# A change to a kernel

A Trainium2 kernel in raw Bass. Each change is traced through the code before it is run; then its result is given, and at the end why.

## The inputs

The reference program's inputs, by name, type and shape:

~~~text
x: float32 [2, 1024, 256]
ctx_1024: float32 [2, 77, 256]
mask_Bx1xS2_if1: int32 [2, 1, 77]
L0_attn_w_attn: float32 [256, 768]
L0_attn_b_attn: float32 [768]
L0_attn_w_proj: float32 [256, 256]
L0_attn_b_proj: float32 [256]
L0_xattn_Wq: float32 [256, 256]
L0_xattn_bq: float32 [256]
L0_xattn_Wk: float32 [256, 256]
L0_xattn_bk: float32 [256]
L0_xattn_Wv: float32 [256, 256]
L0_xattn_bv: float32 [256]
L0_xattn_Wo: float32 [256, 256]
L0_xattn_bo: float32 [256]
L0_ffn_centroids: float32 [8, 256]
L0_ffn_ln_g: float32 [8, 256]
L0_ffn_ln_b: float32 [8, 256]
L0_ffn_w1: float32 [8, 1024, 256]
L0_ffn_b1: float32 [8, 1024]
L0_ffn_w2: float32 [8, 256, 1024]
L0_ffn_b2: float32 [8, 256]
L1_attn_W_qkv: float32 [256, 3072]
L1_attn_b_qkv: float32 [3072]
L1_attn_W_out: float32 [1024, 256]
L1_attn_b_out: float32 [256]
L1_xattn_w_q: float32 [256, 256]
L1_xattn_b_q: float32 [256]
L1_xattn_w_k: float32 [256, 256]
L1_xattn_b_k: float32 [256]
L1_xattn_w_v: float32 [256, 256]
L1_xattn_b_v: float32 [256]
L1_xattn_w_o: float32 [256, 256]
L1_xattn_b_o: float32 [256]
L1_ffn_ln1_w: float32 [256]
L1_ffn_ln2_w: float32 [256]
L1_ffn_wq: float32 [256, 256]
L1_ffn_wk: float32 [256, 256]
L1_ffn_wv: float32 [256, 256]
L1_ffn_wo: float32 [256, 256]
L1_ffn_gate_w: float32 [8, 256]
L1_ffn_w1: float32 [8, 512, 256]
L1_ffn_w2: float32 [8, 256, 512]
L1_ffn_w3: float32 [8, 512, 256]
~~~

## The kernel

This version passes the check below. Parts that the changes do not touch are left out, as marked.

~~~python
import numpy as np
import concourse.bass as bass
from concourse import mybir
from contextlib import ExitStack
F32 = mybir.dt.float32
BF16 = mybir.dt.bfloat16
I32 = mybir.dt.int32
ALU = mybir.AluOpType
ACT = mybir.ActivationFunctionType
AX = mybir.AxisListType
B, S, D = 2, 1024, 256
T = B * S
P = 128
NT = T // P
KD = D // P
C = 256
NC = T // C
CT = C // P
SC = 77
HEADS = 16
E = 8
R = 256
# ... lines 23 to 49 left out
def in_stages(step):
    for c in range(NC + 2):
        step(chunk(c), chunk(c - 1), chunk(c - 2))
# ... lines 53 to 58 stand in the diff
class ResidualBias:
    def __init__(self, st, G, bias):
        self.X, self.bias = G["X"], bias
        self.rows, self.loaded = st.sb("bias", [P, 1, D]), st.sem("bias_loaded")
    def load(self, pool):
        pool.dma_start(self.rows[:, 0, :], self.bias.partition_broadcast(P)).then_inc(self.loaded, 16)
# ... lines 65 to 68 left out
class Stage:
    def __init__(self, nc, name):
        self.nc, self.name, self.ctx, self.sems = nc, name, ExitStack(), []
# ... lines 72 to 78 left out
    def sb(self, name, shape, dt=F32):
        return self.ctx.enter_context(self.nc.sbuf_tensor(f"{self.name}_{name}", shape, dt))
    def ps(self, name, shape, dt=F32):
        return self.ctx.enter_context(self.nc.psum_tensor(f"{self.name}_{name}", shape, dt))
    def sem(self, name):
        self.sems.append(self.nc.alloc_semaphore(name=f"{self.name}_{name}"))
        return self.sems[-1]
# ... lines 86 to 88 left out
    def __init__(self, nc, G, tag, *, wo=None, wf=None, bf=None, fscale=None, wv=None, bv=None, gate=None, ln2=None,
                 rope=False):
        self.nc, self.G, self.tag, self.given = nc, G, tag, dict(wo=wo, wf=wf, bf=bf, fscale=fscale, wv=wv, bv=bv,
                                                                 gate=gate, ln2=ln2)
        self.loaded, self.n, self.rope = G["weights_loaded"][tag], 0, rope
        self.has = {name for name, w in self.given.items() if w is not None}
        self.kf = wo.shape[0] // P if wo is not None else 0
        self.v_cols = wv.shape[1] if wv is not None else 0
    def __enter__(self):
        self.home = Stage(self.nc, self.tag + "w")
        sb, given = self.home.sb, self.given
# ... lines 100 to 125 left out
    def load(self, eng):
        for dst, src in self.loads:
            eng.dma_start(dst, src).then_inc(self.loaded, 16)
class ContextParts:
    def __init__(self, home, NL):
        W = B * SC
        self.keys = [home.sb(f"keys{l}", [P, KD, 3, W], BF16) for l in range(NL)]
        self.mask = home.sb("mask", [1, HEADS // 2, W], BF16)
        self.stored, self.n = home.sem("stored"), 16 * (NL * KD + 1)
class ContextWeights:
    def __init__(self, nc, G, ctxT, mask, layers):
        self.nc, self.loaded, self.given = nc, G["weights_loaded"]["c"], (ctxT, mask, layers)
    def __enter__(self):
        self.home = Stage(self.nc, "cw")
        sb, (ctxT, mask, layers) = self.home.sb, self.given
        W, NL = B * SC, len(layers)
# ... lines 142 to 153 left out
    def load(self, eng):
        for dst, src in self.loads:
            eng.dma_start(dst, src).then_inc(self.loaded, 16)
def setup_stage(nc, G, x, context):
    with Stage(nc, "init") as st:
        filled, shaped, done = st.sem("filled"), st.sem("shaped"), st.sem("done")
        mS = st.sb("maskS", [P, P])
        mT = st.sb("maskT", [P, P])
# ... lines 162 to 167 left out
        with st.block() as block:
# ... lines 169 to 193 left out
            def _(dve):
                dve.wait_ge(shaped, 5)
                dve.tensor_copy(G["identb"][:], G["ident"][:])
                dve.tensor_copy(G["maskS"][:], mS[:])
                dve.tensor_copy(G["maskT"][:], mT[:]).then_inc(done, 1)
# ... lines 199 to 202 left out
                for n, name in enumerate(whole_numbers):
                    dve.wait_ge(counted, n + 1)
# ... lines 205 to 211 stand in the diff
    v_parts = max(1, v_cols // 512)
    n_rows_units = CT * v_parts if v_cols else (CT if "gate" in has else 0)
    NU = n_units + n_rot + n_rows_units
    SETS = [list(range(s, min(s + 4, n_units))) for s in range(0, n_units, 4)]
    NS = len(SETS)
    USET = len(SETS[0]) if SETS else 0
    RP = 4 if NU >= 4 else 2
    assert 2 * NU % RP == 0 and (NS <= 1 or NS % 2 == 0)
    passes = 1 if norm in ("ln", "rms") else 2
# ... lines 221 to 227 stand in the diff
        if rope:
# ... lines 229 to 244 left out
        if NS and wide is None:
# ... lines 246 to 260 stand in the diff
        xn_ready, turned, xT_ready = st.sem("xn_ready"), st.sem("turned"), st.sem("xT_ready")
# ... lines 262 to 266 left out
        f_out = [st.sem(f"f_stored{p}") for p in range(2)]
        v_out = [st.sem(f"v_stored{p}") for p in range(2)]
        if rows_out is not None:
            z = xn if norm == "rms" else [st.sb(f"z{p}", [P, CT, D]) for p in range(2)]
# ... lines 271 to 283 left out
        store_per_use = 16 if wide is not None else 16 * USET
# ... lines 285 to 303 left out
        def store_values(eng, piece):
            c, p, r = piece
            if v_cols:
                eng.wait_ge(dve_free, (c + 1) * sum(dve_frees))
                dst, src = values_store(piece)
                eng.dma_start(dst, src).then_inc(v_out[p], 16)
        def store_last(eng, which):
            if which == 0 and v_cols:
                eng.wait_ge(dve_free, NC * sum(dve_frees))
                dst, src = values_store(chunk(LAST))
                eng.dma_start(dst, src).then_inc(last_out, 16)
# ... lines 315 to 321 stand in the diff
                    eng.wait_ge(f_out[p], (NC // 2 - (last and p == LAST % 2)) * max(1, NS) * store_per_use)
                if v_cols:
                    eng.wait_ge(v_out[p], (NC // 2 - (last and p == LAST % 2)) * 16)
        with st.block() as block:
            @block.sync
            def _(sp):
# ... lines 328 to 336 stand in the diff
                        for dst, src, sem in later_loads:
# ... lines 338 to 352 left out
                elif rows_out is not None:
                    c, p, r = chunk(LAST)
                    sp.wait_ge(xn_ready if norm == "rms" else z_ready, NC)
                    sp.dma_start(rows_out[c * C:(c + 1) * C, :].rearrange("(t p) d -> p t d", p=P), z[p][:]
                                 ).then_inc(last_out, 16)
# ... lines 358 to 364 stand in the diff
                    def step(front, back):
# ... lines 366 to 368 left out
                        pool.wait_ge(xn_ready if norm == "rms" else z_ready, c + 1)
# ... lines 370 to 375 left out
                if wide is not None:
# ... lines 377 to 386 left out
                    for b in range(2):
                        pool.wait_ge(fb_out[b], NC * NS // 2 * 16)
                    return
                def step(front, middle, back):
                    if back and back[0] < LAST:
# ... lines 392 to 397 stand in the diff
            def _(pe):
# ... lines 399 to 692 left out
def context_stage(nc, G, tag, weights, kept, next_weights, outs, mask_out):
    W = B * SC
    NL = len(outs)
    HG = HEADS // 4
    with Stage(nc, tag) as st:
        cT, mi, wks, wvs, bks, bvs = weights.cT, weights.mi, weights.wks, weights.wvs, weights.bks, weights.bvs
        loaded, n_loads = weights.loaded, weights.n
        f, r = st.sb("f", [P, KD, W]), st.sb("r", [P, KD, W])
        parts, mb, stored = kept.keys, kept.mask, kept.stored
# ... lines 702 to 706 left out
        with st.block() as block:
            @block.gpsimd
            def _(pool):
# ... lines 710 to 715 stand in the diff
            @block.scalar
# ... lines 717 to 737 left out
            @block.vector
# ... lines 739 to 744 stand in the diff
                dve.tensor_scalar(mb[:], mf[0:1, :].unsqueeze(1).broadcast_to([1, 2 * HG, W]), -MASKED, MASKED,
                                  ALU.mult, ALU.add)
                for l in range(NL):
# ... lines 748 to 761 left out
                    for b in range(B):
                        dve.tensor_tensor(v[l][:, :, b, :, 0:16], psV[l][b][0:SC, 0:D].rearrange("p (g h r) -> p g h r", r=16, h=4),
# ... lines 764 to 771 stand in the diff
    loads = []
    for kind, parts in enumerate((CROSS_MAIN, CROSS_REST)):
        for s, (_, part) in enumerate(parts):
# ... lines 775 to 778 left out
    if mask is not None:
        for e in range(2):
# ... lines 781 to 787 stand in the diff
    scale = float(hd) ** -0.5
    MAX_ROW = CROSS_MAX + masked
# ... lines 790 to 804 left out
    def slots_of(n):
        if n >= NP:
# ... lines 807 to 817 stand in the diff
        psC = [st.ps(f"cols{i}", [P, 512]) for i in range(3)]
        psO = st.ps("out", [P, 512])
        ones_set = [st.sem(f"ones_set{p}") for p in range(4)]
        main_ld = [st.sem(f"main_loaded{p}") for p in range(4)]
        rest_ld = [st.sem(f"rest_loaded{p}") for p in range(4)]
# ... lines 823 to 826 left out
# ... lines 827 to 833 stand in the diff
            src = q[:, g % B, 64 * (g // B):64 * (g // B + 1)].rearrange("i (e r m) t -> e i r (m t)", e=2, m=2)
            for s, (part, _) in enumerate((CROSS_MAIN, CROSS_REST)[kind]):
# ... lines 836 to 838 left out
        def load(eng, g, kind):
            for dst, src in loads_of(g, kind):
                eng.dma_start(dst, src).then_inc((main_ld, rest_ld)[kind][g % 4], 16)
# ... lines 842 to 845 left out
        with st.block() as block:
            @block.sync
            def _(sp):
                def place(g):
                    p = g % 4
                    sp.wait_ge(mt_done, g + 1)
                    for e in range(2):
                        for i in range(2):
                            row = 64 * e + MAX_ROW + i
# ... lines 855 to 882 stand in the diff
                late_bias.load(pool)
                for g in range(NG - 1):
# ... lines 885 to 892 left out
            def _(pe):
# ... lines 894 to 902 left out
# ... lines 903 to 910 stand in the diff
                            mm = pe.matmul(dst[:, e, t * SC:(t + 1) * SC], qs[p][ROWS_K[e], 0, m, w, t * P:(t + 1) * P],
                                           keys[ROWS_K[e], 0, g // B, m, g % B, :], start=True, stop=True)
# ... lines 913 to 924 left out
                def cols_pair(n):
# ... lines 926 to 932 stand in the diff
                        wait(pe, ex_done, 2 * n + e - 2)
                        pe.matmul(dst[e][0:SC, :], keys[MAIN_K[e], 0, g // B, m, g % B, :], qs[p][MAIN_K[e], 0, m, w, :],
# ... lines 935 to 938 left out
                def values(u):
# ... lines 940 to 942 left out
                    for h in range(H):
# ... lines 944 to 954 stand in the diff
# ... lines 955 to 958 left out
# ... lines 959 to 964 stand in the diff
# ... lines 965 to 971 left out
                act.wait_ge(o_done, 2 * NG)
                for dst, src in list(stores_of(NG - 1))[2:]:
                    act.dma_start(dst, src).then_inc(last_stored, 16)
# ... lines 975 to 982 stand in the diff
# ... lines 983 to 987 left out
                    dve.tensor_reduce(mx[g % 2][:, :, m, w, :], view, AX.X, ALU.max).then_inc(s_free, 1)
# ... lines 989 to 1017 left out
                for n in range(NP):
# ... lines 1019 to 1021 left out
                    elif n >= 3:
# ... lines 1023 to 1031 stand in the diff
    scale = float(hd) ** -0.5
# ... lines 1033 to 1037 left out
    VC = hd + 1
# ... lines 1039 to 1068 left out
    CUT = NPOS
# ... lines 1070 to 1072 left out
        first = stream(g)[len(steps[0]) + 4:] if g == 0 else stream(g)[CUT:]
# ... lines 1074 to 1076 left out
    def plan(g):
# ... lines 1078 to 1087 left out
        for some, costs in parts:
            work, time = np.cumsum([cost(s) for s in some]), np.cumsum(costs)
            due += [done + int(np.searchsorted(work, tm / time[-1] * work[-1] * (1 + 1e-9), side="right"))
                    for tm in time]
# ... lines 1092 to 1104 stand in the diff
        psR = [st.ps(f"rows{b}", [P, 2, 512]) for b in range(2)]
# ... lines 1106 to 1117 stand in the diff
        st_ready, ex_done, pv_done = st.sem("cols_ready"), st.sem("exp_done"), st.sem("pv_done")
        o_turned, o_done = st.sem("out_turned"), st.sem("out_done")
        stored = [st.sem(f"stored{p}") for p in range(3)]
        late_bias = ResidualBias(st, G, bias) if bias is not None else None
        def scores_loads(g, kind, which):
            p = g % 3
            x, t = ((q, qs), (k, ks))[which]
            for s, parts in enumerate((MAIN_PARTS, REST_PARTS)[kind]):
                for e in range(2):
                    rows = slice(64 * e + 16 * s, 64 * e + 16 * s + 16)
                    src = x[parts[which], g % B, 64 * (g // B) + 32 * e:64 * (g // B) + 32 * (e + 1)]
                    yield t[p][rows, kind].rearrange("r m a t -> r (m a t)"), src.rearrange("(r m) t -> r (m t)", m=2)
# ... lines 1130 to 1132 left out
        n_main = 2 * 2 * len(MAIN_PARTS)
        n_rest = n_main + 1
        def load_main(eng, g, which):
            for dst, src in scores_loads(g, 0, which):
                eng.dma_start(dst, src).then_inc(main_ld[3 if g == 1 else g % 3], 16)
        def load_rest(eng, g, which):
            for dst, src in scores_loads(g, 1, which):
                eng.dma_start(dst, src).then_inc(rest_ld[3 if g == 1 else g % 3], 16)
# ... lines 1141 to 1158 stand in the diff
                    for which in range(2):
                        load_rest(sp, g, which)
                def place(g, w):
                    p = g % 3
                    sp.wait_ge(mt_done, 2 * g + w + 1)
                    for m in range(2):
# ... lines 1165 to 1172 stand in the diff
                        place(g, 1)
# ... lines 1174 to 1177 left out
                    if g == 0:
# ... lines 1179 to 1195 stand in the diff
                    load_rest(pool, 1, which)
# ... lines 1197 to 1208 left out
            def _(pe):
# ... lines 1210 to 1278 left out
                def values(g, n):
# ... lines 1280 to 1290 left out
                    for h in range(H):
                        mm = pe.matmul(psO[32 * h:32 * h + VC, a:b], vs[p][:, i, h, :], pr[ug % RING][:, h, a:b],
# ... lines 1293 to 1300 stand in the diff
                for g in range(NG):
# ... lines 1302 to 1312 left out
                for n in range(NPER - LAG, NPER):
# ... lines 1314 to 1325 stand in the diff
                        at = g * NPER + n
# ... lines 1327 to 1332 left out
                act.wait_ge(o_done, 2 * NG)
                for dst, src in stores(NG - 1, (2, 3)):
# ... lines 1335 to 1350 stand in the diff
                    dve.tensor_reduce(mxw[w][:, a, hp, :, t % 4:t % 4 + 1], src[:, :, 0:n], AX.X, ALU.max
# ... lines 1352 to 1393 left out
                for g in range(NG):
# ... lines 1395 to 1408 left out
                    if turned_unit:
# ... lines 1410 to 1416 stand in the diff
    HQ = QT // 2
    scale = float(hd) ** -0.5
    ROWS = 2 * HQ
    RING = QT
# ... lines 1421 to 1428 stand in the diff
        vs = [st.sb(f"vs{p}", [P, QT, 2 * (hd + 1)]) for p in range(2)]
# ... lines 1430 to 1437 left out
        on = [st.sb(f"on{w}", [P, 512]) for w in range(2)]
# ... lines 1439 to 1442 left out
        psO = [st.ps(f"out{w}", [P, 512]) for w in range(2)]
        ld = [st.sem(f"loaded{p}") for p in range(2)]
        rld = [st.sem(f"rows_loaded{p}") for p in range(2)]
# ... lines 1446 to 1455 left out
        stored = [st.sem(f"stored{w}") for w in range(2)]
        late_bias = ResidualBias(st, G, bias)
        with st.block() as block:
            @block.sync
            def _(sp):
                def load_qk(front):
                    g, p, r = front
                    feats, cols = bass.ds(r * P, P), slice(p * S, (p + 1) * S)
                    sp.dma_start(kf[p][:], k[feats, cols]).then_inc(ld[p], 16)
                    sp.dma_start(qf[p][:], q[feats, cols]).then_inc(ld[p], 16)
# ... lines 1466 to 1473 stand in the diff
                                 v[bass.ds(r, 1), :, p * QT:(p + 1) * QT, :].rearrange("g p t x -> p (g t x)")
# ... lines 1475 to 1501 left out
                def step(front, back):
# ... lines 1503 to 1514 left out
                    for w in range(2):
# ... lines 1516 to 1529 left out
                        if later or w:
                            sums_from_rows(u - 1, 1 - w)
# ... lines 1532 to 1537 stand in the diff
                        store(u, 1, p, r)
                two_halves_peeled(sp, n_groups, step)
                for w in range(2):
                    sp.wait_ge(stored[w], 16 * n_groups)
# ... lines 1542 to 1776 left out
def moe_stage(nc, G, tag, K, rows, sums, table_of_weights, *, F, w1, w2, w3=None, b1=None, b2=None, g=None, b=None, reload=None,
              prefetch=None):
    R = PIECE[K]
# ... lines 1780 to 1784 left out
    RT = R // P
# ... lines 1786 to 1801 left out
        first = st.sb("first", [P, NT])
        oh = st.sb("onehot", [P, E, KN], BF16)
        before = st.sb("earlier", [P, 1 + E * KN])
# ... lines 1805 to 1848 left out
        d_ready, y_ready = st.sem("down_ready"), st.sem("y_ready")
        stored = [st.sem(f"stored{p}") for p in range(2)]
        n_ld = 16 * (3 + RT if affine else 3)
# ... lines 1852 to 2123 left out
def decoder(nc, A, out):
    G = {"cos": A["cos"], "sin": A["sin"]}
    Q16 = nc.dram_tensor("q16_scratch", (3, B, D, S), BF16, kind="Internal").ap()
    K16 = nc.dram_tensor("k16_scratch", (3, B, D, S), BF16, kind="Internal").ap()
    V16 = nc.dram_tensor("v16_scratch", (HEADS // 4, 2 * B, P, 4, 4 * 17), F32, kind="Internal").ap()
# ... lines 2129 to 2133 left out
    OA = nc.dram_tensor("attn_scratch", (D, T), F32, kind="Internal").ap()
    SW = nc.dram_tensor("sums_wide_scratch", (2, 2, 4, 512), F32, kind="Internal").ap()
    OW = nc.dram_tensor("attn_wide_scratch", (1024, T), F32, kind="Internal").ap()
    ZD = nc.dram_tensor("rows_scratch", (T, D), F32, kind="Internal").ap()
    SE = nc.dram_tensor("sums_scratch", (T + R, D), F32, kind="Internal").ap()
    WT = nc.dram_tensor("slot_weights_scratch", (2 * T, 1), F32, kind="Internal").ap()
    def units(*scratches):
        return [scr[:, :, m * P:(m + 1) * P, :] for scr in scratches for m in range(KD)]
    a16 = dict(q=Q16, k=K16, v=V16, o=OA)
    with Stage(nc, "g") as g:
        for name in ("X", "Y"):
            G[name] = g.sb(name, [P, NT, D])
        G["ident"], G["lower"], G["ones"], G["sel16"] = (g.sb(n, [P, P]) for n in ("ident", "lower", "ones", "sel16"))
        G["x_loaded"] = g.sem("x_loaded")
        rows_loaded = [g.sem(f"rows_loaded{c}") for c in range(NC)]
        G["identb"], G["maskS"], G["maskT"] = (g.sb(n, [P, P], BF16) for n in ("identb", "maskSb", "maskTb"))
# ... lines 2150 to 2154 left out
        G["zerosb"] = g.sb("zerosb", [P, 512], BF16)
# ... lines 2156 to 2166 stand in the diff
            with ContextWeights(nc, G, A["ctxT"], A["mask"], [(A["wk1"], A["bk1"], A["wv1"], A["bv1"]),
# ... lines 2168 to 2182 stand in the diff
            token_stage(nc, G, "t3", w, rows_loaded=rows_loaded, norm="ln", resid=G["X"], units=[None] * 16, wide=QKW, wide_b=QKB, outs=VW,
# ... lines 2184 to 2198 stand in the diff
# ... lines 2199 to 2204 left out
    w, bias = a["L0_attn_w_attn"], a["L0_attn_b_attn"]
    wq, wk, bq, bk = w[:, :D], w[:, D:2 * D], bias[:D], bias[D:2 * D]
    hd = D // HEADS
# ... lines 2208 to 2256 left out
~~~

## The check

Each version is built for the chip and then run in the instruction-level simulator with its race detector on. The run must end, and the outputs must be finite and agree with the reference within bounds. A version can fail by a data race, a semaphore race, a deadlock, NaN or inf, wrong values, a read of memory that it has not written, or a refusal by the build. The simulator fills memory that was never written with NaN and refuses most reads of bytes that still belong to an earlier tile.

## Change 1, to the kernel above

~~~diff
--- before.py
+++ after.py
@@ -53,6 +53,42 @@
 def wait(eng, sem, value):
     if not isinstance(value, int) or value > 0:
         eng.wait_ge(sem, value)
+MAIN_PARTS = ((0, 0), (0, 1), (1, 0))
+REST_PARTS = ((2, 0), (0, 2), (1, 1))
+CROSS_MAIN = ((0, 1), (0, 0), (1, 0))
+CROSS_REST = ((0, 2), (1, 1), (2, 0))
+class FirstGroup:
+    def __init__(self, G, tag, q, k=None, v=None, ones=False):
+        self.G, self.q, self.k, self.v, self.ones = G, q, k, v, ones
+        self.main_loaded, self.rest_loaded = G["first_main_loaded"][tag], G["first_rest_loaded"][tag]
+        self.n_main = 16 * 6 * (1 + (k is not None))
+        self.n_rest = self.n_main + 16 * (v is not None)
+    def scores(self, eng, x, tile, which, kind, sem):
+        narrow = self.k is not None
+        parts = ((MAIN_PARTS, REST_PARTS) if narrow else (CROSS_MAIN, CROSS_REST))[kind]
+        for s, pair in enumerate(parts):
+            for e in range(2):
+                eng.dma_start(tile[64 * e + 16 * s:64 * e + 16 * s + 16, kind].rearrange("r m a t -> r (m a t)"),
+                              x[pair[which], 0, 32 * e:32 * (e + 1)].rearrange("(r m) t -> r (m t)", m=2)).then_inc(sem, 16)
+    def load_main(self, eng):
+        self.scores(eng, self.q, self.G["first_q"], 0, 0, self.main_loaded)
+        if self.k is not None:
+            self.scores(eng, self.k, self.G["first_k"], 1, 0, self.main_loaded)
+    def load_rest(self, eng):
+        self.scores(eng, self.q, self.G["first_q"], 0, 1, self.rest_loaded)
+        if self.k is not None:
+            self.scores(eng, self.k, self.G["first_k"], 1, 1, self.rest_loaded)
+        if self.v is not None:
+            eng.dma_start(self.G["first_v"][:].rearrange("p (a t) h x -> p a (t h x)", a=2),
+                          self.v.rearrange("g o p t x -> (g o) p (t x)")[0:2].rearrange("a p x -> p a x")
+                          ).then_inc(self.rest_loaded, 16)
+class FirstRows:
+    def __init__(self, G, tag, attn):
+        self.G, self.attn, self.kf, self.loaded = G, attn, attn.shape[0] // P, G["attn_loaded"][tag]
+    def load(self, eng):
+        for c in range(2):
+            eng.dma_start(self.G["first_rows"][c][:, 0:self.kf, :], self.attn[:, c * C:(c + 1) * C].rearrange("(k p) t -> p k t", p=P)
+                          ).then_inc(self.loaded[c], 16)
 def zero_products(pe, G, bank, n):
     for _ in range(n):
         pe.matmul(bank, G["zerosb"][:, 0:P], G["zerosb"][:], start=True, stop=True)
@@ -205,7 +241,7 @@
                     dve.tensor_copy(G[name][:], ints[name][:])
 def token_stage(nc, G, tag, weights, *, norm, attn=None, resid=None, units=(), wide=None, heads_group=4, hd=16, outs=None,
                 wide_b=None, x_loaded=None, rows_out=None, later_loads=(), later_from=None,
-                sums=None, rows_loaded=None):
+                sums=None, rows_loaded=None, attn_from=None, next_group=None):
     has, kf, v_cols, rope = weights.has, weights.kf, weights.v_cols, weights.rope
     n_units = len(units)
     n_rot = n_units if rope else 0
@@ -221,7 +257,7 @@
     dve_frees = [u >= n_units + n_rot for u in range(NU)]
     with Stage(nc, tag) as st:
         if attn is not None:
-            ot = [st.sb(f"attnT{p}", [P, kf, C]) for p in range(2)]
+            ot = [G["first_rows"][p][:, 0:kf, :] for p in range(2)]
         wo, wfs, bfs, fsc = weights.wo, weights.wf, weights.bf, weights.fscale
         wvs, bvs, wg, ln2s = weights.wv, weights.bv, weights.gate, weights.ln2
         w_ld, n_loads = weights.loaded, weights.n
@@ -246,15 +282,17 @@
             assert NS == 1
             first_cast, rest_ready, second_cast = st.sem("first_cast"), st.sem("rest_ready"), st.sem("second_cast")
             rr = [st.sb(f"r{p}", [P, USET, C]) for p in range(2)]
-            parts = [st.sb(f"parts{p}", [P, USET, 3, C], BF16) for p in range(2)]
+            parts = [st.sb("parts0", [P, USET, 3, C], BF16), G["last_parts"][:, 0:USET]]
         HPG = v_cols // hd
         if HPG:
-            vst = [st.sb(f"v{p}", [P, HPG // heads_group, CT, heads_group, hd + 1]) for p in range(2)]
+            vst = [st.sb("v0", [P, HPG // heads_group, CT, heads_group, hd + 1]),
+                   G["last_values"] if wide is None else st.sb("v1", [P, HPG // heads_group, CT, heads_group, hd + 1])]
         psY = [st.ps(f"psY{p}", [P, CT, D]) for p in range(2)]
         psX = [st.ps(f"psX{p}", [P, CT, KD, P]) for p in range(2)]
         psP = [st.ps(f"psP{p}", [P, 512]) for p in range(RP)]
-        o_ld = [st.sem(f"attn_loaded{p}") for p in range(2)]
-        last_out, last_parts = st.sem("last_stored"), st.sem("last_parts_ready")
+        o_ld = G["attn_loaded"].get(tag)
+        last_out = G["last_stored"].get(tag) or st.sem("last_rows_stored")
+        last_parts, ones_set = st.sem("last_parts_ready"), st.sem("ones_set")
         x_stored = st.sem("x_stored")
         y_ready, y_free = st.sem("y_ready"), st.sem("y_free")
         var_ready, sd_ready = st.sem("var_ready"), st.sem("sd_ready")
@@ -315,7 +353,6 @@
             eng.wait_ge(last_parts, 1)
             for dst, src in list(stores(chunk(LAST), 0))[which::2]:
                 eng.dma_start(dst, src).then_inc(last_out, 16)
-        n_last = 16 * (USET + (v_cols > 0))
         def all_stored(eng, last):
             for p in range(2):
                 if NS:
@@ -328,9 +365,23 @@
                 def step(front, back):
                     if front and attn is not None:
                         c, p, r = front
-                        wait(sp, y_ready, c - 1)
-                        sp.dma_start(ot[p][:], attn[:, c * C:(c + 1) * C].rearrange("(k p) t -> p k t", p=P)
-                                     ).then_inc(o_ld[p], 16)
+                        if c >= 2:
+                            wait(sp, y_ready, c - 1)
+                            if c == NC // 2 and attn_from is not None:
+                                sp.wait_ge(*attn_from)
+                            sp.dma_start(ot[p], attn[:, c * C:(c + 1) * C].rearrange("(k p) t -> p k t", p=P)
+                                         ).then_inc(o_ld[p], 16)
+                    if front and next_group is not None:
+                        if front[0] == NC - 2:
+                            if next_group.ones:
+                                sp.wait_ge(ones_set, 2)
+                            for p in range(2):
+                                sp.wait_ge(f_out[p], NC // 4 * store_per_use)
+                                if v_cols:
+                                    sp.wait_ge(v_out[p], NC // 4 * 16)
+                            next_group.load_main(sp)
+                        if front[0] == NC - 1:
+                            next_group.load_rest(sp)
                     if not back:
                         if later_from is not None:
                             sp.wait_ge(later_from.stored, later_from.n)
@@ -358,7 +409,6 @@
                     sp.wait_ge(last_out, 16)
                 elif NS:
                     store_last(sp, 0)
-                    sp.wait_ge(last_out, n_last)
             @block.gpsimd
             def _(pool):
                 if rows_out is not None:
@@ -392,6 +442,10 @@
                         store_sets(pool, back)
                     if middle and middle[0] < LAST:
                         store_values(pool, middle)
+                if next_group is not None and next_group.ones:
+                    for e in range(2):
+                        pool.memset(G["first_q"][64 * e + 32:64 * e + 64, 0], 1.0).then_inc(ones_set, 1)
+                    pool.wait_ge(ones_set, 2)
                 in_stages(step)
                 all_stored(pool, True)
             @block.tensor
@@ -710,6 +764,8 @@
                 for l in range(NL):
                     for e in range(2):
                         pool.memset(G["ctx_keys"][l][64 * e + 32:64 * e + 64, 0], 1.0)
+                for e in range(2):
+                    pool.memset(G["first_k"][64 * e + 32:64 * e + 64, 0], 1.0)
             @block.sync
             def _(sp):
                 next_weights.load(sp)
@@ -739,6 +795,10 @@
             def _(dve):
                 for l in range(NL):
                     dve.memset(G["ctx_values"][l][:].rearrange("p g (h x) -> p (g h) x", x=17)[:, :, 16:17], 1.0)
+                for name, src in (("ident", "identb"), ("maskS", "maskS"), ("maskT", "maskT")):
+                    for half in range(2):
+                        for e in range(2):
+                            dve.tensor_copy(G["halves"][name][half][64 * e:64 * (e + 1), :], G[src][64 * half:64 * (half + 1), :])
                 dve.wait_ge(loaded, n_loads)
                 dve.tensor_scalar(mf[:], mi[:], 0.0, None, ALU.not_equal)
                 dve.drain()
@@ -764,8 +824,6 @@
                                           bvs[l][:].rearrange("p (g h r) -> p g h r", r=16, h=4), ALU.add)
                     dve.drain()
                     dve.memset(G["tick"][:], 0.0).then_inc(done, 1)
-CROSS_MAIN = ((0, 1), (0, 0), (1, 0))
-CROSS_REST = ((0, 2), (1, 1), (2, 0))
 CROSS_MAX = 16 * len(CROSS_MAIN)
 def context_loads(G, layer, k, mask):
     kt, sem = G["ctx_keys"][layer], G["ctx_loaded"][layer]
@@ -781,7 +839,7 @@
             row = 64 * e + CROSS_MAX
             loads.append((kt[row:row + 1, 0].rearrange("r g m b s -> r (g m b s)"), mask, sem))
     return loads
-def cross_attention_stage(nc, G, tag, *, layer, q, o, masked, n_loads, bias, prefetch):
+def cross_attention_stage(nc, G, tag, *, layer, q, o, masked, n_loads, bias, prefetch, first, rows_ahead, scores_from):
     H, hd = 4, 16
     NG = (HEADS // H) * B
     QT = S // P
@@ -807,11 +865,11 @@
             return [("turn", NG - 1, 0)] if n == NP else []
         return [s for s in (("step", n // 4, n % 4), ("turn", n // 4 - 1, 0)) if s in at_slot and (s[0] == "step" or n % 4 == 0)]
     with Stage(nc, tag) as st:
-        qs = [st.sb(f"qs{p}", [P, 2, 2, 2, 512], BF16) for p in range(4)]
+        qs = [G["first_q"]] + [st.sb(f"qs{p}", [P, 2, 2, 2, 512], BF16) for p in (1, 2, 3)]
         pr = [st.sb(f"probs{r}", [SC, H, 512]) for r in range(RING)]
         turned, divided = st.sb("turned", [P, 16, 32]), st.sb("divided", [P, 16, 32])
         inverse = st.sb("inverse", [P, 16, 1])
-        on = [st.sb(f"on{p}", [P, S]) for p in range(3)]
+        on = [st.sb("on0", [P, S]), G["last_on"], st.sb("on2", [P, S])]
         mx = [st.sb(f"mx{p}", [P, 2, 2, 2, QT // 2]) for p in range(2)]
         nparts = [st.sb(f"nparts{p}", [TR, 2, P], BF16) for p in range(2)]
         psR = [st.ps(f"rows{b}", [P, 2, 512]) for b in range(2)]
@@ -827,7 +885,7 @@
         pv_done, o_done = st.sem("pv_done"), st.sem("out_done")
         o_turned = st.sem("out_turned")
         stored = [st.sem(f"stored{p}") for p in range(3)]
-        last_stored = st.sem("last_stored")
+        last_stored = G["last_stored"][tag]
         late_bias = ResidualBias(st, G, bias)
         n_ld = 2 * len(CROSS_MAIN)
         def loads_of(g, kind):
@@ -855,28 +913,29 @@
                             sp.dma_start(qs[p][row:row + 1, 0].rearrange("p m w (t q) -> p (m w t) q", q=P),
                                          nparts[g % 2][TR // 2 * e:TR // 2 * (e + 1), i, :]).then_inc(mld[g % 2], 16)
                 def fetch(g):
+                    if g % B:
+                        sp.wait_ge(*scores_from)
                     if masked and g < 4:
                         sp.wait_ge(ones_set[g], 2)
                     wait(sp, st_ready, 8 * (g - 3))
                     load(sp, g, 0)
                     load(sp, g, 1)
-                fetch(0)
+                fetch(2)
                 place(0)
-                fetch(2)
                 prefetch.load(sp)
                 for g in range(1, NG):
                     place(g)
                     if g + 2 < NG:
                         fetch(g + 2)
+                sp.wait_ge(stored[(NG - 2) % 3], ((NG - 2) // 3 + 1) * H * 16)
+                rows_ahead.load(sp)
                 sp.wait_ge(o_done, 2 * NG)
                 for dst, src in list(stores_of(NG - 1))[:2]:
                     sp.dma_start(dst, src).then_inc(last_stored, 16)
-                sp.wait_ge(last_stored, 16 * H)
             @block.gpsimd
             def _(pool):
                 if masked:
-                    for p in (0, 1):
-                        pool.memset(qs[p][96:128, 0], 1.0).then_inc(ones_set[p], 1)
+                    pool.memset(qs[1][96:128, 0], 1.0).then_inc(ones_set[1], 1)
                     for p in (2, 3):
                         for e in range(2):
                             pool.memset(qs[p][64 * e + 32:64 * e + 64, 0], 1.0).then_inc(ones_set[p], 1)
@@ -903,8 +962,11 @@
                 def rows_step(g, j):
                     p, w, m = g % 4, j // 2, j % 2
                     dst = psR[at_slot[("step", g, j)] % 2]
-                    if j == 0:
-                        pe.wait_ge(main_ld[p], 16 * n_ld * (g // 4 + 1))
+                    if g == 0:
+                        if j == 0:
+                            pe.wait_ge(first.main_loaded, first.n_main)
+                    elif j == 0:
+                        pe.wait_ge(main_ld[p], 16 * n_ld * (g // 4 + (p > 0)))
                     bank_free(("step", g, j))
                     for t in range(QT // 2):
                         for e in range(2):
@@ -926,7 +988,10 @@
                     g, w, m = n // 4, n // 2 % 2, n % 2
                     p = g % 4
                     if n % 4 == 0:
-                        pe.wait_ge(rest_ld[p], 16 * n_ld * (g // 4 + 1))
+                        if g == 0:
+                            pe.wait_ge(first.rest_loaded, first.n_rest)
+                        else:
+                            pe.wait_ge(rest_ld[p], 16 * n_ld * (g // 4 + (p > 0)))
                         pe.wait_ge(mld[g % 2], 16 * 4 * (g // 2 + 1))
                     dst = [psC[(2 * n + e) % 3] for e in range(2)]
                     for e in range(2):
@@ -944,11 +1009,10 @@
                         mm = pe.matmul(psO[32 * h:32 * h + hd + 1, :], values_of[:, g, (hd + 1) * h:(hd + 1) * (h + 1)],
                                        pr[u % RING][:, h, :], start=True, stop=True)
                     mm.then_inc(pv_done, 1)
-                zero_products(pe, G, psO[:], 20)
+                zero_products(pe, G, psO[:], 1)
                 pe.wait_ge(G["ctx_loaded"][layer], n_loads)
                 for n in range(AHEAD):
                     run(n)
-                    zero_products(pe, G, psO[:], 1)
                 for n in range(NP):
                     cols_pair(n)
                     run(n + AHEAD)
@@ -959,6 +1023,7 @@
             def _(act):
                 if masked:
                     act.wait_ge(ones_set[1], 2)
+                act.wait_ge(*scores_from)
                 load(act, 1, 0)
                 load(act, 1, 1)
                 for n in range(NP):
@@ -975,8 +1040,7 @@
             @block.vector
             def _(dve):
                 if masked:
-                    for p in range(2):
-                        dve.memset(qs[p][32:64, 0], 1.0).then_inc(ones_set[p], 1)
+                    dve.memset(qs[1][32:64, 0], 1.0).then_inc(ones_set[1], 1)
                 dve.memset(divided[:], 0.0)
                 def maximum(g, j):
                     w, m = j // 2, j % 2
@@ -1023,9 +1087,7 @@
                         divide(n // 2 - 1)
                 turn_out(NP // 2 - 1)
                 divide(NP // 2 - 1)
-MAIN_PARTS = ((0, 0), (0, 1), (1, 0))
-REST_PARTS = ((2, 0), (0, 2), (1, 1))
-def narrow_attention_stage(nc, G, tag, *, q, k, v, o, causal=False, bias=None, prefetch):
+def narrow_attention_stage(nc, G, tag, *, q, k, v, o, causal=False, bias=None, prefetch, first, rows_ahead, scores_from):
     H, hd = 4, 16
     NG = (HEADS // H) * B
     QT = S // P
@@ -1092,13 +1154,13 @@
             done += len(some)
         return due
     with Stage(nc, tag) as st:
-        qs = [st.sb(f"qs{p}", [P, 2, H // 2, 2, 512], BF16) for p in range(3)]
-        ks = [st.sb(f"ks{p}", [P, 2, H // 2, 2, 512], BF16) for p in range(3)]
-        vs = [st.sb(f"vs{p}", [P, QT, H, VC]) for p in range(3)]
+        qs = [G["first_q"]] + [st.sb(f"qs{p}", [P, 2, H // 2, 2, 512], BF16) for p in (1, 2)]
+        ks = [G["first_k"]] + [st.sb(f"ks{p}", [P, 2, H // 2, 2, 512], BF16) for p in (1, 2)]
+        vs = [G["first_v"]] + [st.sb(f"vs{p}", [P, QT, H, VC]) for p in (1, 2)]
         pr = [st.sb(f"probs{r}", [P, H, 512]) for r in range(RING)]
         turned, divided = st.sb("turned", [P, 16, 32]), st.sb("divided", [P, 16, 32])
         inverse = st.sb("inverse", [P, 16, 1])
-        on = [st.sb(f"on{p}", [P, S]) for p in range(3)]
+        on = [st.sb("on0", [P, S]), G["last_on"], st.sb("on2", [P, S])]
         mxw = [st.sb(f"mxw{w}", [P, 2, H // 2, 2, QT // 2]) for w in range(2)]
         mx = st.sb("mx", [P, TR])
         nparts = [st.sb(f"nparts{w}", [TR, 2, P], BF16) for w in range(2)]
@@ -1106,12 +1168,11 @@
         psC = [st.ps(f"cols{b}", [P, 512]) for b in range(3)]
         psO = st.ps("out", [P, 512])
         if causal:
-            mask = {n: [st.sb(f"{n}{b}", [P, P], BF16) for b in range(2)] for n in ("ident", "maskS", "maskT")}
-            masks_set = st.sem("masks_set")
+            mask = G["halves"]
         main_ld = [st.sem(f"main_loaded{p}") for p in range(4)]
         rest_ld = [st.sem(f"rest_loaded{p}") for p in range(4)]
         mld = [[st.sem(f"max_placed{p}{w}") for w in range(2)] for p in range(3)]
-        ones_set = [st.sem("first_ones_set"), st.sem("other_ones_set")]
+        ones_set = st.sem("ones_set")
         out_zeroed = st.sem("out_zeroed")
         s_ready, s_free = st.sem("rows_ready"), st.sem("rows_free")
         mx_ready, mt_ready, mt_done = st.sem("max_ready"), st.sem("max_turned"), st.sem("max_read")
@@ -1141,18 +1202,22 @@
             if which == 0:
                 eng.dma_start(*values_load(g)).then_inc(rest_ld[3 if g == 1 else g % 3], 16)
         def loaded(sems, g, n):
-            return (sems[3], 16 * n) if g == 1 else (sems[g % 3], 16 * n * (g // 3 + (g % 3 != 1)))
+            if g == 0:
+                return (first.main_loaded, first.n_main) if sems is main_ld else (first.rest_loaded, first.n_rest)
+            return (sems[3], 16 * n) if g == 1 else (sems[g % 3], 16 * n * (g // 3 + (g % 3 == 2)))
         def stores(g, some):
             for h in some:
                 at = 64 * (g // B) + 16 * h
                 yield o[at:at + 16, S * (g % B):S * (g % B + 1)], on[g % 3][32 * h:32 * h + 16, :]
-        last_stored = st.sem("last_stored")
+        last_stored = G["last_stored"][tag]
         with st.block() as block:
             @block.sync
             def _(sp):
                 def load(g):
                     if g == 2:
-                        sp.wait_ge(ones_set[1], 4)
+                        sp.wait_ge(ones_set, 4)
+                    if g % B:
+                        sp.wait_ge(*scores_from)
                     wait(sp, pv_done, (g - 2) * NUG)
                     for which in range(2):
                         load_main(sp, g, which)
@@ -1165,8 +1230,6 @@
                         for i in range(2):
                             sp.dma_start(qs[p][MAX_ROW + i:P:64, 0, m, w].rearrange("p (t q) -> p t q", q=P),
                                          nparts[w][TR // 2 * m:TR // 2 * (m + 1), i, :]).then_inc(mld[p][w], 16)
-                load_main(sp, 0, 0)
-                load_rest(sp, 0, 0)
                 place(0, 0)
                 for g in range(NG):
                     if causal:
@@ -1179,17 +1242,18 @@
                         prefetch.load(sp)
                     if g + 1 < NG:
                         place(g + 1, 0)
+                sp.wait_ge(stored[(NG - 2) % 3], ((NG - 2) // 3 + 1) * H * 16)
+                rows_ahead.load(sp)
                 sp.wait_ge(o_done, 2 * NG)
                 for dst, src in stores(NG - 1, (0, 1)):
                     sp.dma_start(dst, src).then_inc(last_stored, 16)
-                sp.wait_ge(last_stored, 16 * H)
             @block.gpsimd
             def _(pool):
-                pool.memset(ks[0][96:128, 0], 1.0).then_inc(ones_set[0], 1)
                 for p in (1, 2):
                     for e in range(2):
-                        pool.memset(ks[p][64 * e + 32:64 * e + 64, 0], 1.0).then_inc(ones_set[1], 1)
-                pool.wait_ge(ones_set[1], 2)
+                        pool.memset(ks[p][64 * e + 32:64 * e + 64, 0], 1.0).then_inc(ones_set, 1)
+                pool.wait_ge(ones_set, 2)
+                pool.wait_ge(*scores_from)
                 for which in range(2):
                     load_main(pool, 1, which)
                 for which in range(2):
@@ -1293,8 +1357,6 @@
                                        start=i == 0, stop=ug + 1 == unit_end[w] and part == 1)
                     if part == 1:
                         mm.then_inc(pv_done, 1)
-                if causal:
-                    pe.wait_ge(masks_set, 1)
                 for slot in prologue():
                     run(slot)
                 pe.wait_ge(out_zeroed, 1)
@@ -1314,12 +1376,6 @@
                     values(NG - 1, n)
             @block.scalar
             def _(act):
-                first = list(scores_loads(0, 0, 1))
-                for n, (dst, src) in enumerate(first):
-                    if n == 4:
-                        act.wait_ge(ones_set[0], 2)
-                    act.dma_start(dst, src).then_inc(main_ld[0], 16)
-                load_rest(act, 0, 1)
                 for g in range(NG):
                     for n, (ug, hp) in enumerate(periods):
                         w, i, c0 = ugs[ug]
@@ -1335,16 +1391,8 @@
                     act.dma_start(dst, src).then_inc(last_stored, 16)
             @block.vector
             def _(dve):
-                dve.memset(ks[0][32:64, 0], 1.0).then_inc(ones_set[0], 1)
                 dve.memset(psO[:], 0.0).then_inc(out_zeroed, 1)
                 dve.memset(divided[:], 0.0)
-                if causal:
-                    for name, src in (("ident", "identb"), ("maskS", "maskS"), ("maskT", "maskT")):
-                        for half in range(2):
-                            for e in range(2):
-                                ins = dve.tensor_copy(mask[name][half][64 * e:64 * (e + 1), :],
-                                                      G[src][64 * half:64 * (half + 1), :])
-                    ins.then_inc(masks_set, 1)
                 def maximum(g, w, j, src):
                     t, hp, a, n = steps[w][j]
                     dve.wait_ge(s_ready, g * NS + w * len(steps[0]) + j + 1)
@@ -1410,7 +1458,7 @@
                         divide(*turned_unit)
                 turn_out(NG - 1, 1)
                 divide(NG - 1, 1)
-def wide_attention_stage(nc, G, tag, *, q, k, qb, kb, v, o, sums, bias, prefetch):
+def wide_attention_stage(nc, G, tag, *, q, k, qb, kb, v, o, sums, bias, prefetch, rows_ahead):
     hd = 64
     n_groups = HEADS // 2 * B
     QT = S // P
@@ -1421,8 +1469,9 @@
     NADD = 6
     added_at = (1, 1, 2, 3, 4, 4, 5, 6)
     with Stage(nc, tag) as st:
-        qs = [st.sb(f"qs{p}", [P, S], BF16) for p in range(2)]
-        ks = [st.sb(f"ks{p}", [P, S], BF16) for p in range(2)]
+        rows_home = G["first_q"][:].rearrange("p k m w t -> p (k m w t)")
+        qs = [rows_home[:, S * p:S * (p + 1)] for p in (0, 1)]
+        ks = [rows_home[:, S * p:S * (p + 1)] for p in (2, 3)]
         qf = [st.sb(f"qf{p}", [P, S]) for p in range(2)]
         kf = [st.sb(f"kf{p}", [P, S]) for p in range(2)]
         nmx = [st.sb(f"nmx{p}", [P, S], BF16) for p in range(2)]
@@ -1466,8 +1515,8 @@
                 def load_rows(front):
                     g, p, r = front
                     feats, cols = bass.ds(r * P, P), slice(p * S, (p + 1) * S)
-                    sp.dma_start(qs[p][:], qb[feats, cols]).then_inc(rld[p], 16)
-                    sp.dma_start(ks[p][:], kb[feats, cols]).then_inc(rld[p], 16)
+                    sp.dma_start(qs[p], qb[feats, cols]).then_inc(rld[p], 16)
+                    sp.dma_start(ks[p], kb[feats, cols]).then_inc(rld[p], 16)
                 def load_v(front):
                     g, p, r = front
                     sp.dma_start(vs[p][:].rearrange("p t x -> p (t x)"),
@@ -1532,6 +1581,9 @@
                             spread_inverses(u - 1, 1 - w)
                     if not front:
                         store(u - 1, 0, p, r)
+                        for w in range(2):
+                            sp.wait_ge(stored[w], 16 * (n_groups - 1))
+                        rows_ahead.load(sp)
                         sums_to_rows(u, 1)
                         sums_from_rows(u, 1)
                         spread_inverses(u, 1)
@@ -2156,11 +2208,29 @@
         G["eps"], G["tick"] = g.sb("eps", [P, 1]), g.sb("tick", [1, 1])
         G["ctx_keys"] = [g.sb(f"ctx_keys{l}", [P, 2, HEADS // 4, 2, B, SC], BF16) for l in range(2)]
         G["ctx_values"] = [g.sb(f"ctx_values{l}", [SC, HEADS // 4 * B, 4 * 17]) for l in range(2)]
+        G["first_q"], G["first_k"] = (g.sb(n, [P, 2, 2, 2, 512], BF16) for n in ("first_q", "first_k"))
+        G["first_v"] = g.sb("first_v", [P, S // P, 4, 17])
+        G["first_rows"] = [g.sb(f"first_rows{p}", [P, 8, C]) for p in range(2)]
+        G["last_parts"], G["last_values"] = g.sb("last_parts", [P, 4, 3, C], BF16), g.sb("last_values", [P, 4, CT, 4, 17])
+        G["last_on"] = g.sb("last_on", [P, S])
+        G["halves"] = {n: [g.sb(f"{n}_half{b}", [P, P], BF16) for b in range(2)] for n in ("ident", "maskS", "maskT")}
+        for what in ("first_main_loaded", "first_rest_loaded"):
+            G[what] = {tag: g.sem(f"{what}_{tag}") for tag in ("a0", "a1", "a4", "a5")}
+        G["last_stored"] = {tag: g.sem(f"last_stored_{tag}") for tag in ("a0", "a1", "a4", "a5", "t0", "t1", "t4", "t5")}
+        G["attn_loaded"] = {tag: [g.sem(f"attn_loaded{p}_{tag}") for p in range(2)] for tag in ("t1", "t2", "t4", "t5", "t6")}
         G["ctx_loaded"] = [g.sem(f"ctx_loaded{l}") for l in range(2)]
         G["logits"] = g.sb("logits", [P, NT, E])
         G["weights_loaded"] = {tag: g.sem(f"weights_loaded_{tag}") for tag in ("c", "t0", "t1", "t2", "t3", "t4", "t5", "t6")}
         def weights(tag, **what):
             return TokenWeights(nc, G, tag, **what)
+        narrow = dict(q=Q16, k=K16, v=V16)
+        firsts = {"a0": FirstGroup(G, "a0", **narrow), "a1": FirstGroup(G, "a1", Q16, ones=True), "a4": FirstGroup(G, "a4", Q16),
+                  "a5": FirstGroup(G, "a5", **narrow)}
+        rows_of = {tag: FirstRows(G, tag, attn) for tag, attn in (("t1", OA), ("t2", OA), ("t4", OW), ("t5", OA), ("t6", OA))}
+        def around(tag, ahead, behind, n_last):
+            return dict(first=firsts[tag], rows_ahead=rows_of[behind], scores_from=(G["last_stored"][ahead], 16 * n_last))
+        def rows_from(tag):
+            return (G["last_stored"][tag], 16 * 4)
         ctx = [context_loads(G, 0, CK[0], CM), context_loads(G, 1, CK[1], None)]
         with weights("t0", wf=A["wf0"], bf=A["bf0"], wv=A["wv0"], bv=A["bv0"], rope=True) as w:
             kept = ContextParts(w.home, 2)
@@ -2168,15 +2238,15 @@
                                                               (A["wk4"], A["bk4"], A["wv4"], A["bv4"])]) as cw:
                 setup_stage(nc, G, A["x"], cw)
                 context_stage(nc, G, "c", cw, kept, w, CK, CM)
-            token_stage(nc, G, "t0", w, later_from=kept, x_loaded=G["x_loaded"], norm="ln", resid=G["X"], units=units(Q16, K16), outs=V16,
+            token_stage(nc, G, "t0", w, next_group=firsts["a0"], later_from=kept, x_loaded=G["x_loaded"], norm="ln", resid=G["X"], units=units(Q16, K16), outs=V16,
                         later_loads=ctx[0] + ctx[1])
         with weights("t1", wo=A["wo0"], wf=A["wq1"], bf=A["bq1"]) as w:
-            narrow_attention_stage(nc, G, "a0", causal=True, bias=A["bo0"], prefetch=w, **a16)
-            token_stage(nc, G, "t1", w, norm="ln", attn=OA, resid=G["X"], units=units(Q16))
+            narrow_attention_stage(nc, G, "a0", causal=True, bias=A["bo0"], prefetch=w, **around("a0", "t0", "t1", 5), **a16)
+            token_stage(nc, G, "t1", w, attn_from=rows_from("a0"), next_group=firsts["a1"], norm="ln", attn=OA, resid=G["X"], units=units(Q16))
         with weights("t2", wo=A["wo1"], gate=A["cent"]) as w:
             cross_attention_stage(nc, G, "a1", layer=0, q=Q16, o=OA, masked=True, n_loads=16 * len(ctx[0]), bias=A["bo1"],
-                                  prefetch=w)
-            token_stage(nc, G, "t2", w, norm="ln_ln", attn=OA, resid=G["X"], rows_out=ZD, sums=SE)
+                                  prefetch=w, **around("a1", "t1", "t2", 2))
+            token_stage(nc, G, "t2", w, attn_from=rows_from("a1"), norm="ln_ln", attn=OA, resid=G["X"], rows_out=ZD, sums=SE)
         with weights("t3", wf=A["wf3"], bf=A["bf3"], wv=A["wv3"], bv=A["bv3"]) as w:
             moe_stage(nc, G, "e2", 1, ZD, SE, WT, F=1024, w1=A["w1_2"], w2=A["w2_2"], b1=A["b1_2"], b2=A["b2_2"],
                       g=A["g_2"], b=A["b_2"], reload=rows_loaded, prefetch=w)
@@ -2184,15 +2254,15 @@
                         heads_group=2, hd=64)
         with weights("t4", wo=A["wo3"], wf=A["wq4"], bf=A["bq4"]) as w:
             wide_attention_stage(nc, G, "a3", q=QKW[0:1024], k=QKW[1024:2048], qb=QKB[0:1024], kb=QKB[1024:2048], v=VW, o=OW,
-                                 sums=SW, bias=A["bo3"], prefetch=w)
-            token_stage(nc, G, "t4", w, norm="ln", attn=OW, resid=G["X"], units=units(Q16))
+                                 sums=SW, bias=A["bo3"], prefetch=w, rows_ahead=rows_of["t4"])
+            token_stage(nc, G, "t4", w, next_group=firsts["a4"], norm="ln", attn=OW, resid=G["X"], units=units(Q16))
         with weights("t5", wo=A["wo4"], wf=A["wf5"], fscale=A["ln1"], wv=A["wv5"]) as w:
             cross_attention_stage(nc, G, "a4", layer=1, q=Q16, o=OA, masked=False, n_loads=16 * len(ctx[1]), bias=A["bo4"],
-                                  prefetch=w)
-            token_stage(nc, G, "t5", w, norm="ln_rms", attn=OA, resid=G["X"], units=units(Q16, K16), outs=V16)
+                                  prefetch=w, **around("a4", "t4", "t5", 2))
+            token_stage(nc, G, "t5", w, attn_from=rows_from("a4"), next_group=firsts["a5"], norm="ln_rms", attn=OA, resid=G["X"], units=units(Q16, K16), outs=V16)
         with weights("t6", wo=A["wo5"], ln2=A["ln2"], gate=A["gate"]) as w:
-            narrow_attention_stage(nc, G, "a5", prefetch=w, **a16)
-            token_stage(nc, G, "t6", w, norm="rms", attn=OA, resid=G["Y"], rows_out=ZD, sums=out)
+            narrow_attention_stage(nc, G, "a5", prefetch=w, **around("a5", "t5", "t6", 5), **a16)
+            token_stage(nc, G, "t6", w, attn_from=rows_from("a5"), norm="rms", attn=OA, resid=G["Y"], rows_out=ZD, sums=out)
         moe_stage(nc, G, "e6", 2, ZD, out, WT, F=512, w1=A["w1_6"], w3=A["w3_6"], w2=A["w2_6"])
 def layout(inputs):
     a = {k: np.asarray(v) for k, v in inputs.items()}
~~~

### Trace

1. Inventory, in diff order.
- Part tables move up. `FirstGroup` loads group 0 of q/k/v into `first_q`, `first_k`, `first_v`. `FirstRows` loads attention columns 0..511 into `first_rows`.
- `token_stage`: `ot`, `parts[1]` and narrow `vst[1]` become global. `last_out` becomes global for t0, t1, t4, t5. `n_last` and its wait go. sp gains the `c >= 2` rule, the `attn_from` wait and the `next_group` loads. pool gains the ones memset.
- `context_stage`: ones into `first_k`, and `halves` built on dve.
- `cross_attention_stage`: `qs[0]`, `on[1]` and `last_stored` become global; group 0's loads leave; `scores_from` waits arrive; a `stored` wait precedes `rows_ahead.load`; warm-up products are cut.
- `narrow_attention_stage`: the same, plus `ks[0]`, `vs[0]`, masks and one `ones_set`.
- `wide_attention_stage`: `qs`/`ks` become slices of `first_q`; waits and `rows_ahead.load` are added.
- `decoder`: new buffers, semaphores and arguments.

2. Shapes of the group 0 loads. `tile[rows, kind]` is [16,2,2,512], flattened to 2048. The source is 32 features by 1024 tokens as `(r m) t`, giving [16, 2, 1024]; after its `(r m) t -> r (m t)` rearrange that is also 2048. Each call issues 3 parts x 2 halves = 6 DMAs, so `n_main` = 96 for cross and 192 for narrow. `n_rest` adds 16 for v. For v the destination per partition is [2, 4*68] and the source [2, 272]. The counts and sizes agree.

3. Does t0 read group 0 before it is stored? Group 0 covers tokens 0..1023, chunks 0..3 of C = 256. At front 6, sp waits `f_out[p] >= NC // 4 * store_per_use` = 2 x 16 x 4 = 128 on both parities, and `v_out[p] >= 32`. Chunks 0 and 2 feed p=0, chunks 1 and 3 feed p=1. Early increments from chunk 4 would matter only if its parts were made before chunk 2's store ended. The lines that gate reuse of `parts` are left out, so that point is not judged here. t1 and t4 have USET 2, so 64, and t5 has 128.

4. Chunks 4..7 for odd groups. `all_stored(pool, True)` covers p=0 four times and p=1 three times (1, 3, 5). Chunk 7 goes to `last_out`: USET + v = 5 DMAs in t0/t5, 2 in t1/t4. `around(..., 5)` and `around(..., 2)` match. sp, and act or pool for g=1, wait on `scores_from`. The block boundary carries the rest.

5. Reuse of buffers whose stores now outlive a stage. Chunk 7 uses parity 1: `last_parts` and `last_values`. a0 waits `last_stored["t0"]` in full before t1 rewrites `last_parts`. Attention group 7 uses on[7 % 3] = on[1] = `last_on`; t1 at c=4 waits `attn_from` of 64, ahead of a1. The same chain holds for t2, t5 and t6.

6. Load counts. Narrow `loaded`: g=2 one, g=3 one, g=4 one (g=1 uses semaphore 3), g=5 two, g=6 two, g=7 two; these match with group 0 moved out. Cross: g//4 + (p>0) gives g=4 one and g=5 two. Correct.

7. Ones rows. t1 pool fills rows 32..63 and 96..127 of `first_q`; sp waits `ones_set` 2 before `load_main` overwrites rows 32..47 and 96..111. Row 48 stays one, and masked MAX_ROW is 49. `fetch(2)` waits ones_set[2], and no remaining first-round fetch takes g=0. For a5, `first_k` keeps its ones, because the wide stage slices only `first_q`, 4 x 1024 = 4096 elements. a4 is unmasked, so `ones` stays false.

8. `ot`: chunks 0 and 1 come from `first_rows`, and `c >= 2` waits y_ready c-1. Each parity's first increment comes from `FirstRows.load`. t4 needs kf=8, the buffer's depth. `halves` are written on dve in stage c and read in a0, blocks later, so the removed `masks_set` wait has a stage boundary in its place.

9. Wide rows ahead. Before the last group's final half, sp waits `stored[w] >= 16*(n_groups-1)` for both w. These are the 15 earlier groups, batch 0 included, and group 15 is batch 1. sp has already issued group 14's stores, so the wait can end.

10. Narrow and cross rows ahead. `FirstRows.load` reads `attn[:, c*C:(c+1)*C]`, c = 0 and 1, over all 256 features of OA. Batch 0 is written by g = 0, 2, 4, 6 at `S * (g % B)`. The one wait is `stored[(NG - 2) % 3]` with NG=8: stored[0] >= 3*64 = 192. It counts groups 0, 3 and 6 only.

11. Is group 2 covered otherwise? It stores from on[2], reused by group 5. If the divide into on[2] waits for that store, group 2 precedes group 5's divide and so group 6's. Transitively ordered.

12. Is group 4 covered? It stores from on[1] on stored[1]. Its next reuse is group 7. Group 7's divide comes after group 6's, and sp's `o_done, 2 * NG` stands after `rows_ahead.load(sp)`. Group 6's chain waits stored[0] for its own buffer, not group 4's store. Group 4 writes features 128..191, columns 0..1023 of OA, and the load reads exactly those features for columns 0..511.

13. Does the queue order it? Cross pool has `for g in range(NG - 1)`, so groups 4 and 6 probably share an issuing queue. The Trainium skill's DMA page says completion is not FIFO per issuing engine, and that a DMA reading what another wrote must wait for the first one's completion semaphore. Group 6's semaphore says nothing of group 4's writes. The store loop's body is left out; no printed line gives sp an edge from stored[1]. Group 4's store is two groups old, so values would normally be right; the order is missing.

14. Remaining places. Global SBUF grows by about 16 KiB (first q/k), 16 KiB (rows), 6 KiB, 4 KiB and some 6 KiB more, partly taken back in most stages but not in the moe stages; that total cannot be formed. psO in cross still gets one full-bank product before use. The 26 new semaphores cannot be totalled.

15. Weighing. Counts, shapes and global buffer lifetimes hold where visible. The open fault is the OA read in a0, met first there and again in a1, a4 and a5, against group 4's store. It exists on every build; whether it is reported depends on stores of one queue being treated as unordered. Forecast: a data race in DRAM, with a pass possible if queue order is credited.

Verdict before the run: it fails with a data race (chance of passing: 47 in 100).

### Result

The version passed the check. It also gave the right result on a Trainium2 chip.

## Why change 1 passed

A near version failed with a data race:

~~~text
RaceCondition: Serialization hazard (Pool instruction with Q7 core 0 writing SBUF partitions 32-47 then Pool instruction with Q7 core 2 writing SBUF partitions 32-47): the earlier instruction is Pool instruction #135 and engine Pool is only synchronized with Pool instructions through #134 when the current instruction issues; two Q7 cores both reading, or both writing, the same 16 SBUF partitions at the same time can corrupt data and hang the Pool engine (seen on trn2 hardware). Make the Pool engine wait for the earlier instruction's completion before it issues the current one.
Earlier instruction:
[cut]
~~~

From that version to this one:

~~~diff
--- before.py
+++ after.py
@@ -446,4 +446,5 @@
                     for e in range(2):
                         pool.memset(G["first_q"][64 * e + 32:64 * e + 64, 0], 1.0).then_inc(ones_set, 1)
+                    pool.wait_ge(ones_set, 2)
                 in_stages(step)
                 all_stored(pool, True)
@@ -1009,4 +1010,5 @@
                                        pr[u % RING][:, h, :], start=True, stop=True)
                     mm.then_inc(pv_done, 1)
+                zero_products(pe, G, psO[:], 1)
                 pe.wait_ge(G["ctx_loaded"][layer], n_loads)
                 for n in range(AHEAD):
~~~

The easiest place to break is the new Pool work in `token_stage`: `pool.memset(G["first_q"][64 * e + 32:64 * e + 64, 0], 1.0)`. For e=0 it starts at partition 32, so Q7 core 0 writes partitions 32-47. A later Pool instruction that starts at partition 0 gives those partitions to core 2.

The line that keeps this right is `pool.wait_ge(ones_set, 2)` just after the loop. Both memsets increment `ones_set`, so 2 means both are complete before Pool issues anything else.

The near version lacks that line. Its message reports core 0, then core 2, writing partitions 32-47, with Pool synchronized only through #134 while the earlier instruction is #135. Instruction #135 is likely the e=0 memset; the later instruction is not named, and is likely one starting at partition 0. The wait `sp.wait_ge(ones_set, 2)` orders the loads on sp but holds nothing on Pool.

The deciding rule, that two cores may not write the same 16 partitions unless Pool waits for completion, comes from the message. The Trainium skill's GPSIMD page agrees that consecutive Pool instructions are no barrier between cores.

The trace in hindsight. Step 13 went wrong, and the forecast in step 15 rests on it: "Group 6's semaphore says nothing of group 4's writes." The facts in step 12 about buffers and features hold. Step 13 applied the warning about a later DMA on one engine without computing k. Each store of the narrow stage moves `on[g % 3][32 * h:32 * h + 16, :]` to `o[at:at + 16, ...]`, so both slowest dims are 16 and k is 16; the cross stage's `stores_of` is left out and is likely the same. The skill's DMA page says each engine's increment is strongly ordered and lands after every earlier write from that engine. The full `stored[0]` count of group 6 therefore likely covers group 4's earlier stores on the same 16 engines. The pass agrees with this but does not prove that rule.

Step 7 quoted sp's wait on `ones_set` but never asked what holds Pool's own next instruction. The start partition in `64 * e + 32` and the line `pool.wait_ge(ones_set, 2)` were printed, and are the real risk and its closure.

To carry over. When a change adds Pool compute on partitions that do not start at 0, check that Pool itself waits for its completion or drains before a later Pool instruction maps another Q7 core to them; a wait on another engine alone does not do this. Before calling two DMAs unordered, compute k and see what the full, strongly ordered count covers.
